# A change to a kernel

A Trainium2 kernel in raw Bass. Each change is traced through the code before it is run; then its result is given, and at the end why.

## The inputs

From the reference program:

~~~python
kernel_name = 'mk_gnn_preln_d1_gnn_r8_3109e3'
_drawn_inputs = setup_inputs
def setup_inputs(seed: int=0):
    np.random.seed(seed)
    _w = jnp.asarray
    def _rec_inputs():
        import jax
        import jax.numpy as jnp
        _gk = jax.random.key(seed)
        x = -0.0003713 + 1 * jax.random.normal(jax.random.fold_in(_gk, 1), (6250, 256), jnp.float32)
        _s = jax.random.randint(jax.random.fold_in(_gk, 2), (100000,), 0, 6250, jnp.int32)
        _d = jax.random.randint(jax.random.fold_in(_gk, 3), (100000,), 0, 6250, jnp.int32)
        _loop = jnp.arange(6250, dtype=jnp.int32)
        src = jnp.concatenate([_s, _d, _loop])
        dst = jnp.concatenate([_d, _s, _loop])
        _o = jnp.argsort(dst, stable=True)
        src = src[_o]
        dst = dst[_o]
        edge_attr_65 = 0.000166551 + 1.00014 * jax.random.normal(jax.random.fold_in(_gk, 11), (206250, 65), jnp.float32)
        return (x, src, dst, edge_attr_65)
    x, src, dst, edge_attr_65 = _rec_inputs()
    def _L0_gnn_setup():
        import jax, jax.numpy as jnp
        import numpy as np
        N_NODES = 6250
        N_EDGES = 100000
        D = 256
        F_EDGE = 64
        LN_EPS = 1e-05
        key = jax.random.key(seed)
        ks = jax.random.split(key, 12)
        s = 0.05
        return {'x': jax.random.normal(ks[0], (N_NODES, D), jnp.float32), 'edge_index': jax.random.randint(ks[1], (2, N_EDGES), 0, N_NODES, jnp.int64), 'edge_attr': jax.random.normal(ks[2], (N_EDGES, F_EDGE + 1), jnp.float32), 'W_e1': jax.random.normal(ks[3], (D, F_EDGE), jnp.float32) * s, 'b_e1': jnp.zeros((D,), jnp.float32), 'W_e2': jax.random.normal(ks[4], (D, D), jnp.float32) * s, 'b_e2': jnp.zeros((D,), jnp.float32), 'W_le': jax.random.normal(ks[5], (D, D), jnp.float32) * s, 'b_le': jnp.zeros((D,), jnp.float32), 'W_g1': jax.random.normal(ks[6], (D, D), jnp.float32) * s, 'b_g1': jnp.zeros((D,), jnp.float32), 'ln_g': jnp.ones((D,), jnp.float32), 'ln_b': jnp.zeros((D,), jnp.float32), 'W_g2': jax.random.normal(ks[7], (D, D), jnp.float32) * s, 'b_g2': jnp.zeros((D,), jnp.float32)}
    _L0_gnn_all = _L0_gnn_setup()
    _L0_gnn_in = {k: v for k, v in _L0_gnn_all.items() if k in ('W_e1', 'b_e1', 'W_e2', 'b_e2', 'W_le', 'b_le', 'W_g1', 'b_g1', 'ln_g', 'ln_b', 'W_g2', 'b_g2')}
    del _L0_gnn_all
    return {'x': x, 'src': src, 'dst': dst, 'edge_attr_65': edge_attr_65, 'L0_gnn_W_e1': _L0_gnn_in['W_e1'], 'L0_gnn_b_e1': _L0_gnn_in['b_e1'], 'L0_gnn_W_e2': _L0_gnn_in['W_e2'], 'L0_gnn_b_e2': _L0_gnn_in['b_e2'], 'L0_gnn_W_le': _L0_gnn_in['W_le'], 'L0_gnn_b_le': _L0_gnn_in['b_le'], 'L0_gnn_W_g1': _L0_gnn_in['W_g1'], 'L0_gnn_b_g1': _L0_gnn_in['b_g1'], 'L0_gnn_ln_g': _L0_gnn_in['ln_g'], 'L0_gnn_ln_b': _L0_gnn_in['ln_b'], 'L0_gnn_W_g2': _L0_gnn_in['W_g2'], 'L0_gnn_b_g2': _L0_gnn_in['b_g2']}
def setup_inputs(seed=0):
    import zlib
    import numpy as np
    out = dict(_drawn_inputs(seed))
    spreads = {'L0_gnn_b_e1': (0.0, 2.0),
     'L0_gnn_b_e2': (0.0, 0.445),
     'L0_gnn_b_le': (0.0, 0.1),
     'L0_gnn_b_g1': (0.0, 2.0),
     'L0_gnn_ln_g': (1.0, 0.2),
     'L0_gnn_ln_b': (0.0, 0.1),
     'L0_gnn_b_g2': (0.0, 0.1)}
    factors = {'edge_attr_65': 4.079, 'L0_gnn_W_e1': 4.893}
    for name, (base, spread) in spreads.items():
        noise = np.random.default_rng([zlib.crc32(name.encode()), seed]).standard_normal(out[name].shape)
        drawn = base * np.exp(spread * noise) if base else spread * noise
        out[name] = jnp.asarray(drawn.astype(out[name].dtype))
    for name, factor in factors.items():
        out[name] = (out[name] * factor).astype(out[name].dtype)
    return out
~~~

## The kernel

This version passes the check below. Parts that the changes do not touch are left out, as marked.

~~~python
import concourse.bass as bass
from concourse import mybir
from contextlib import ExitStack
F32 = mybir.dt.float32
F32R = mybir.dt.float32r
I32 = mybir.dt.int32
ALU = mybir.AluOpType
ACT = mybir.ActivationFunctionType
AX = mybir.AxisListType
N = 6250
E = 206250
D = 256
F = 64
EPS = 1e-05
P = 128
# ... lines 16 to 18 left out
ST = 125
# ... lines 20 to 28 left out
NR = 3
NX = 4
NW = 1
LEAD = 3
NM = 4
FUSE = 7
SPLIT = 9
EDGES = 1
LATE = 8
FIRST = 8
ASIDE = 4
COUNT = 12
OWN = 9
HOLD = 2
NXT = 3
# ... lines 44 to 50 stand in the diff
        tables = nc.dram_tensor("gather_table", [NP, D], F32, kind="Internal").ap()
        aggd = nc.dram_tensor("aggregate_table", [NP + P, D], F32, kind="Internal").ap()
        def sb(name, shape, dt=F32, c=ctx):
# ... lines 54 to 60 stand in the diff
        aggT = sb("aggT", [P, 2, NP])
        w1 = sb("w1", [P, D])
        w1r = sb("w1r", [P, 2, D], F32R)
        wcr = sb("wcr", [P, 2, D], F32R)
        c2r = sb("c2r", [P, D], F32R)
        g1r = sb("g1r", [P, D], F32R)
        g2r = sb("g2r", [P, D], F32R)
        onr = sb("onr", [P, P], F32R)
        eps = sb("eps", [P, 1])
        sidx = sb("sidx", [P, TILES], I32)
        slot = sb("slot", [P, TILES])
        gt = sb("gt", [P, TILES])
        base = sb("base", [P, GROUPS])
        base_i = sb("base_i", [1, GROUPS], I32)
        flag_i = sb("flag_i", [1, 1], I32)
        b1 = sb("b1", [P, 2])
        wc = sb("wc", [P, 2, D])
        c2 = sb("c2", [P, D])
        ble = sb("ble", [P, D])
        lng = sb("lng", [P, 2])
        lnb = sb("lnb", [P, 2])
        wg1 = sb("wg1", [P, 2, D])
        wg2 = sb("wg2", [P, 2, D])
        st = sb("st", [P, NT, 6])
        mv = sb("mv", [P, NT, 2])
        rs = sb("rs", [P, NT])
# ... lines 87 to 94 stand in the diff
            iota_i = sb("iota_i", [P, P], I32, c)
            dst_i = sb("dst_i", [P, TILES], I32, c)
            first_i = sb("first_i", [P, GROUPS], I32, c)
            need_i = sb("need_i", [P, NEED, GU], I32, c)
            need = sb("need", [P, GROUPS], F32, c)
            low2 = sb("low2", [P, 5], F32, c)
            bad = sb("bad", [P, 1], F32, c)
            s_w = sem("s_w", c)
            s_i = sem("s_i", c)
            s_m = sem("s_m", c)
            s_io = sem("s_io", c)
            s_z = sem("s_zp", c)
            s_c = sem("s_c", c)
            s_v = sem("s_v", c)
            s_bad = sem("s_bad", c)
# ... lines 110 to 116 stand in the diff
                (wle[:, :, :], W_leT.rearrange("(k p) n -> p k n", p=P)),
                (bg1[:, :], b_g1[None, :]),
                (lng[:, :], ln_g),
                (lnb[:, :], ln_b),
                (bg2[:, :], b_g2[None, :]),
            ]
            edges = [
                (dst_i[:, 0:FULL], dst_m), (dst_i[0:TAIL, FULL:TILES], dst[FULL * P:E][:, None]),
                (sidx[:, 0:FULL], src_m), (sidx[0:TAIL, FULL:TILES], src[FULL * P:E][:, None]),
                (gt[:, 0:FULL], pol_m), (gt[0:TAIL, FULL:TILES], pol[FULL * P:E][:, None]),
                (first_i[:, :], first[None, :].broadcast_to([P, GROUPS])),
            ]
            def weights(eng):
                for dst_ap, src_ap in loads:
                    eng.dma_start(dst_ap, src_ap).then_inc(s_w, 16)
            def indices(eng):
                eng.wait_ge(s_z, 3)
                for dst_ap, src_ap in edges:
                    eng.dma_start(dst_ap, src_ap).then_inc(s_i, 16)
            def gpsimd(eng):
                eng.memset(dst_i[:, FULL:TILES], 2 * NP).then_inc(s_z, 1)
                eng.memset(sidx[:, FULL:TILES], 0).then_inc(s_z, 1)
                eng.memset(gt[:, FULL:TILES], 0.0).then_inc(s_z, 1)
                eng.memset(ones[:, :], 1.0).then_inc(s_m, 1)
                eng.memset(onr[:, :].bitcast(F32), 1.0).then_inc(s_m, 1)
# ... lines 142 to 152 stand in the diff
                for k in range(2):
                    for m in range(2):
                        eng.matmul(bank[0][:, D * k:D * k + D], we2[:, m, P * k:P * k + P], wle[:, m, :],
                                   start=(m == 0), stop=(m == 1))
                for m in range(2):
                    last = eng.matmul(bank[1][:, 0:D], be2[:, m:m + 1].broadcast_to([P, P]), wle[:, m, :],
                                      start=(m == 0), stop=(m == 1))
# ... lines 160 to 166 stand in the diff
                n[0] += 1
                ins.then_inc(s_v, 1)
                eng.wait_ge(s_v, n[0])
            def vector(eng):
                eng.wait_ge(s_io, 2)
# ... lines 172 to 186 stand in the diff
                link(eng, eng.tensor_copy(c2[:, :], bank[1][:, 0:D]))
                yield
                eng.tensor_copy(c2r[0:1, :], c2[0:1, :])
                link(eng, eng.tensor_copy(wcr[:, 0, :], wc[:, 0, :]))
                eng.tensor_tensor(c2r[32:33, :], c2[0:1, :], c2r[0:1, :].bitcast(F32), ALU.subtract)
                eng.tensor_tensor(wcr[:, 1, :], wc[:, 0, :], wcr[:, 0, :].bitcast(F32),
                                  ALU.subtract).then_inc(s_wt, 1)
                yield
            def slots_and_gates(eng):
                w = 4 * GU
                m = FULL // w
# ... lines 198 to 201 left out
                link(eng, eng.tensor_copy(slot[:, :], dst_i[:, :]))
                link(eng, eng.tensor_scalar(base[:, :], base[:, :], float(TOP), None, ALU.min))
                yield
                eng.tensor_copy(base_i[:, :], base[0:1, :])
                eng.tensor_tensor(sv, bv, sv, ALU.subtract)
                eng.tensor_scalar(slot[:, m * w:TILES], slot[:, m * w:TILES], -1.0, base[:, m:m + 1],
                                  ALU.mult, ALU.add).then_inc(s_sl, 1)
                yield
                link(eng, eng.tensor_scalar(gt[:, :], gt[:, :], 0.0, 1.0, ALU.max, ALU.min))
                yield
                link(eng, eng.tensor_scalar(gt[:, :], gt[:, :], 0.01, None, ALU.add))
                yield
            def aside(eng):
                eng.memset(low2[:, :], 0.0)
                eng.tensor_copy(need[:, 3:GROUPS], need_i[:, :, :].rearrange("p a b -> p (a b)")[:, 0:GROUPS - 3])
                yield
                link(eng, eng.tensor_copy(g1r[0:1, :], bg1[:, :]))
                eng.tensor_tensor(g1r[32:33, :], bg1[:, :], g1r[0:1, :].bitcast(F32), ALU.subtract)
                yield
                link(eng, eng.tensor_copy(g2r[0:1, :], bg2[:, :]))
                eng.tensor_tensor(g2r[32:33, :], bg2[:, :], g2r[0:1, :].bitcast(F32), ALU.subtract).then_inc(s_gb, 1)
                yield
                eng.tensor_reduce(low2[:, 0:1], slot[:, 0:FULL], axis=AX.X, op=ALU.max)
                yield
                link(eng, eng.tensor_tensor(need[:, 3:GROUPS], base[:, 3:GROUPS], need[:, 3:GROUPS], ALU.subtract))
                eng.tensor_reduce(low2[:, 4:5], need[:, 3:GROUPS], axis=AX.X, op=ALU.min)
                yield
                eng.tensor_reduce(low2[:, 1:2], slot[:, 0:FULL], axis=AX.X, op=ALU.min)
                yield
                eng.tensor_copy(low2[0:TAIL, 2:3], slot[0:TAIL, FULL:TILES])
                link(eng, eng.tensor_copy(low2[0:TAIL, 3:4], slot[0:TAIL, FULL:TILES]))
                yield
                link(eng, eng.tensor_scalar(low2[:, 0:4:2], low2[:, 0:4:2], 0.0, None, ALU.is_gt))
                eng.tensor_scalar(low2[:, 4:5], low2[:, 4:5], 0.0, None, ALU.is_lt)
                link(eng, eng.tensor_scalar(low2[:, 1:4:2], low2[:, 1:4:2], float(1 - P), None, ALU.is_lt))
                eng.tensor_reduce(bad[:, 0:1], low2[:, :], axis=AX.X, op=ALU.max).then_inc(s_bad, 1)
                yield
            def flag(eng):
                eng.wait_ge(s_f, 1)
                eng.tensor_copy(flag_i[:, :], bank[6][0:1, D:D + 1]).then_inc(s_fl, 1)
            return {"weights": weights, "indices": indices, "gpsimd": gpsimd, "fuse": fuse, "count_bad": count_bad,
                    "vector": vector, "edges": slots_and_gates, "aside": aside, "flag": flag, "s_i": s_i, "n_i": 16 * len(edges), "s_w": s_w,
                    "n_w": 16 * len(loads)}
        s_x = [sem(f"s_x{i}") for i in range(len(NODE_GROUPS))]
        def nodes(c, tag, s_o1, s_o, again, cx):
# ... lines 247 to 262 left out
            def loads(eng):
                for g, (t, n) in enumerate(NODE_GROUPS[:-1]):
                    eng.dma_start(x_sb[:, t:t + n, :],
                                  x[t * P:(t + n) * P, :].rearrange("(t p) d -> p t d", p=P)).then_inc(s_x[g], 16)
                    if g == 0:
                        eng.dma_start(ble[:, :], b_le[None, :].broadcast_to([P, D])).then_inc(s_bl, 16)
                eng.wait_ge(s_z, 1)
                eng.dma_start(x_sb[0:LAST, NT - 1, :], x[(NT - 1) * P:N, :]).then_inc(s_x[-1], 16)
            def stores(eng):
                for g, (t, n) in enumerate(NODE_GROUPS):
# ... lines 273 to 275 left out
                    yield g
            def vector(eng):
# ... lines 278 to 285 left out
                for s in range(G + 1):
                    if s < G:
                        t, n = NODE_GROUPS[s]
                        eng.wait_ge(s_x[s], 16 * (again + 1))
                        for k in range(t, t + n):
                            last = eng.bn_stats(st[:, k, :], x_sb[:, k, :])
                        last.then_inc(s_st, 1)
                        eng.wait_ge(s_st, s + 1)
                        for k in range(t, t + n):
                            last = eng.bn_aggr(mv[:, k, :], st[:, k, :])
                        last.then_inc(s_ag, 1)
# ... lines 297 to 300 left out
                    yield s
            def scalar(eng):
                def evacuate(g):
                    t, n = NODE_GROUPS[g]
                    eng.wait_ge(s_t, g + 1)
                    for k in range(2):
                        last = eng.copy(aggT[:, k, t * P:(t + n) * P], bank[4 + 2 * (g % 2) + k][:, 0:n * P])
                    last.then_inc(s_e, 1)
                eng.wait_ge(s_id, 3)
                def root(g):
                    t, n = NODE_GROUPS[g]
                    eng.wait_ge(s_ag, g + 1)
                    eng.activation(rs[:, t:t + n], mv[:, t:t + n, 1], ACT.Sqrt, bias=eps[:, 0:1]).then_inc(s_sq, 1)
                root(0)
                for g, (t, n) in enumerate(NODE_GROUPS):
# ... lines 316 to 321 left out
                    for j in range(n):
                        last = eng.activation(h[:, g % 2, j, :], x_sb[:, t + j, :], ACT.Relu,
                                              bias=nb[:, t + j:t + j + 1], scale=rs[:, t + j:t + j + 1])
                    last.then_inc(s_h, 1)
# ... lines 326 to 329 left out
                    yield g
                for g in range(G - HOLD - 1, G):
                    evacuate(g)
            def gpsimd(eng):
# ... lines 334 to 339 left out
                for g, (t, n) in enumerate(NODE_GROUPS):
                    eng.wait_ge(s_h, g + 1)
                    for j in range(n):
                        last = eng.tensor_tensor(x_sb[:, t + j, :], h[:, g % 2, j, :], ble[:, :], ALU.add)
                    last.then_inc(s_hb, 1)
                    yield g
            def tensor(eng):
                eng.wait_ge(s_id, 3)
                for g, (t, n) in enumerate(NODE_GROUPS):
# ... lines 349 to 351 left out
                    for j in range(n):
                        for k in range(2):
                            last = eng.transpose(bank[4 + 2 * (g % 2) + k][:, j * P:j * P + P],
                                                 h[:, g % 2, j, k * P:k * P + P], ident[:, :])
                    last.then_inc(s_t, 1)
                    yield g
            return {"loads": loads, "stores": stores, "vector": vector, "scalar": scalar, "gpsimd": gpsimd,
                    "tensor": tensor, "h": h, "s_e": s_e, "s_hb": s_hb, "s_id": s_id}
        s_oa = sem("s_oa")
        s_o1 = sem("s_o1")
        s_wg = sem("s_wg")
        s_wt = sem("s_wt")
        s_sl = sem("s_sl")
# ... lines 365 to 381 stand in the diff
            eng.dma_start(raw[:, n % NR, :], attr_m[n, :, :]).then_inc(r_load[n % NR], 16)
# ... lines 383 to 394 stand in the diff
                s_ob = sem("s_ob", c)
                b = nodes(c, "b", s_ob, s_ob, 1, c)
                block = c.enter_context(nc.Block())
                @block.sync
                def _(eng):
                    eng.wait_ge(n_o, 16 * NT)
                    b["loads"](eng)
                    for _ in b["stores"](eng):
                        pass
                    eng.wait_ge(s_ob, 16 * len(NODE_GROUPS))
                @block.scalar
# ... lines 406 to 418 left out
                    eng.wait_ge(n_o, 16 * NT)
                    for _ in b["vector"](eng):
                        pass
        def edge_path():
            with ExitStack() as c:
                a = setup(c)
                mhl = sb("mhl", [P, 2, 4, 2, D], F32R, c)
                mh = mhl[:, :, :, 0, :]
                ml = mhl[:, :, :, 1, :]
                with ExitStack() as cx:
                    b = nodes(c, "a", s_o1, s_oa, 0, cx)
# ... lines 430 to 435 stand in the diff
                agw = sb("agw", [P, 2, D], F32, c)
                hn = sb("hn", [P, 2, D], F32, c)
                rt = sb("rt", [P, 2, 2, P], F32, c)
                hx = sb("hx", [P, NX, 4, D], F32, c)
# ... lines 440 to 445 stand in the diff
                r_t = sem("r_t", c)
                r_mh = sem("r_mh", c)
                r_ml = sem("r_ml", c)
                r_oh = sem("r_oh", c)
                r_sg = sem("r_sg", c)
                r_ev = sem("r_ev", c)
                r_es = sem("r_es", c)
                n_x = [sem(f"n_x{i}", c) for i in range(NXT)]
                n_up = sem("n_up", c)
                n_st = sem("n_st", c)
                n_ag = sem("n_ag", c)
                n_sq = sem("n_sq", c)
                n_rs = sem("n_rs", c)
                n_hn = sem("n_hn", c)
                n_tu = sem("n_tu", c)
                n_rt = sem("n_rt", c)
                n_dn = sem("n_dn", c)
                n_y = sem("n_y", c)
# ... lines 464 to 469 stand in the diff
                    return min(GU * (t // 6) + t % 6 + 3, GROUPS - 1)
                def home(t):
                    return LA[0] if t == NT - 1 else SG[after(t) % 2]
                def rows(t):
                    return LAST if t == NT - 1 else P
                def seeds(u):
                    return 2 * (u - 2)
                block = c.enter_context(nc.Block())
                @block.sync
                def _(eng):
                    def x_load(t):
# ... lines 481 to 502 left out
                    for n in range(NR, (UNITS + 1) // 2):
                        eng.wait_ge(r_rl, 2 * (n - NR) + 2)
# ... lines 505 to 522 left out
                    for u in range(UNITS):
                        if u >= NX and u % NW == 0:
                            eng.wait_ge(r_t, 2 * (u + NW - 1 - NX) + 2)
                        if u >= LEAD:
                            eng.wait_ge(r_l2, 2 * (u - LEAD) + 2)
                        for j in range(4):
                            t = 4 * u + j
                            eng.indirect_dma_start(out=hx[:, u % NX, j, :], out_offset=None, in_=tables,
                                                   in_offset=bass.IndirectOffsetOnAxis(ap=sidx[:, t:t + 1], axis=0)
                                                   ).then_inc(r_hx[t % (4 * NX)], 16)
                @block.scalar
                def _(eng):
# ... lines 535 to 544 stand in the diff
                            eng.copy(LB[(2 * u + q) % 4][:, :].rearrange("p (j n) -> p j n", j=2),
                                     c2[:, :].rearrange("p (a n) -> p a n", a=1).broadcast_to([P, 2, D])).then_inc(r_sd, 1)
                    def message_high(u, q):
                        if u >= 2:
                            eng.wait_ge(r_sg, u - 1)
                        eng.wait_ge(r_t, 2 * u + q + 1)
                        eng.activation(mh[:, u % 2, 2 * q:2 * q + 2, :],
                                       LB[(2 * u + q) % 4][:, :].rearrange("p (j n) -> p j n", j=2),
                                       ACT.Relu).then_inc(r_mh, 1)
                    def window_out(g):
                        eng.wait_ge(r_sg, min(GU * g + GU, UNITS))
                        if g >= 2:
                            eng.wait_ge(r_tr, g - 1)
                        eng.copy(agw[:, g % 2, :], SG[g % 2][:, D:2 * D]).then_inc(r_ev, 1)
                    def root(t):
                        eng.wait_ge(n_ag, t + 1)
                        eng.activation(rs[:, t:t + 1], mv[:, t:t + 1, 1], ACT.Sqrt, bias=eps[:, 0:1]).then_inc(n_sq, 1)
                    def lift(t):
                        eng.wait_ge(n_tu, t + 1)
                        if t == 0:
                            eng.wait_ge(a["s_w"], a["n_w"])
                        if t >= 2:
                            eng.wait_ge(n_dn, t - 1)
                        for k in range(2):
                            last = eng.activation(rt[:, t % 2, k, :], home(t)[:, D + k * P:D + k * P + P], ACT.Relu,
                                                  bias=lnb[:, k:k + 1], scale=lng[:, k:k + 1])
                        last.then_inc(n_rt, 1)
                    eng.wait_ge(b["s_id"], 1)
                    eng.activation(rs[:, NT - 1:NT], eps[:, :], ACT.Sqrt)
                    for g in b["scalar"](eng):
                        if g == SPLIT:
# ... lines 576 to 581 stand in the diff
                    hidden_high(1)
                    eng.wait_ge(s_wt, 2)
                    for u in range(UNITS):
                        t = TILE_AFTER.get(u // GU - 1)
                        if u % GU == 6 and t is not None:
                            lift(t)
                        if u + 2 < UNITS:
                            hidden_high(u + 2)
                        message_high(u, 0)
                        message_high(u, 1)
                        if u % GU == 0 and u >= GU:
                            window_out(u // GU - 1)
# ... lines 594 to 597 left out
                        if u + 2 < UNITS:
                            seed(u + 2)
                    root(NT - 3)
                    window_out(GROUPS - 1)
                    lift(NT - 3)
                    root(NT - 2)
                    root(NT - 1)
                    lift(NT - 2)
                    lift(NT - 1)
                @block.vector
                def _(eng):
                    def hidden_low(u):
# ... lines 610 to 618 stand in the diff
                        eng.tensor_tensor(oh[:, u % 3, :, :],
                                          iota[:, :].rearrange("p (a n) -> p a n", a=1).broadcast_to([P, 4, P]),
                                          slot[:, 4 * u:4 * u + 4].rearrange("p (j n) -> p j n", n=1).broadcast_to([P, 4, P]),
                                          ALU.is_equal).then_inc(r_oh, 1)
                    def total(u, q):
                        eng.wait_ge(r_l2, 2 * u + q + 1)
                        for j in range(2):
                            t = 4 * u + 2 * q + j
                            eng.wait_ge(r_hx[t % (4 * NX)], 16 * (t // (4 * NX) + 1))
                            b = LB[(2 * u + q) % 4][:, D * j:D * j + D]
                            last = eng.scalar_tensor_tensor(out=b, in0=b, scalar=gt[:, t:t + 1],
                                                            in1=hx[:, u % NX, 2 * q + j, :],
                                                            op0=ALU.mult, op1=ALU.add)
                        last.then_inc(r_t, 1)
                    def message_low(u):
                        if u >= 2:
                            eng.wait_ge(r_sg, u - 1)
                        for q in range(2):
                            eng.wait_ge(r_mh, 2 * u + q + 1)
                            eng.scalar_tensor_tensor(out=ml[:, u % 2, 2 * q:2 * q + 2, :],
# ... lines 639 to 641 left out
                                                     op0=ALU.max, op1=ALU.subtract).then_inc(r_ml, 1)
# ... lines 643 to 662 left out
                        eng.wait_ge(n_sq, t + 1)
                        eng.reciprocal(rs[:, t:t + 1], rs[:, t:t + 1]).then_inc(n_rs, 1)
                    def norm(t):
                        eng.wait_ge(n_rs, t + 1)
                        if t >= 2:
                            eng.wait_ge(n_tu, t - 1)
                        eng.tensor_scalar(hn[:, t % 2, :], home(t)[:, 0:D], mv[:, t, 0:1], rs[:, t:t + 1],
                                          ALU.subtract, ALU.mult).then_inc(n_hn, 1)
                    def finish(t):
                        eng.wait_ge(n_dn, t + 1)
                        eng.wait_ge(n_x[t % NXT], 16 * (t // NXT + 1))
# ... lines 674 to 680 stand in the diff
                            next(own)
                    for _ in own:
                        pass
                    raw_low(eng, 0)
                    raw_low(eng, 1)
                    own = a["edges"](eng)
                    next(own)
                    next(own)
                    aside = a["aside"](eng)
                    for _ in own:
                        pass
# ... lines 692 to 732 left out
                        stats(t)
                        moments(t)
                    for t in (NT - 2, NT - 1):
                        invert(t)
                        norm(t)
                    finish(NT - 3)
                    finish(NT - 2)
                    finish(NT - 1)
                @block.tensor
                def _(eng):
                    c2w = c2r[:, :].rearrange("p (a n) -> p a n", a=1).broadcast_to([P, 2, D])
# ... lines 744 to 757 stand in the diff
                        if u == 0:
                            eng.wait_ge(s_wt, 2)
                        if u == 1:
                            eng.wait_ge(b["s_e"], len(NODE_GROUPS))
                        for q in range(2):
                            seeded = u >= 2
                            if seeded:
                                eng.wait_ge(r_sd, seeds(u) + q + 1)
                            else:
                                eng.matmul(LB[(2 * u + q) % 4][:, :], onr[:, :], c2w, start=True, stop=False)
                            for j in range(2):
                                o = LB[(2 * u + q) % 4][:, D * j:D * j + D]
                                e0 = (2 * q + j) * P
                                eng.matmul(o, hh[:, u % 2, e0:e0 + P], wcr[:, 0, :], start=False, stop=False,
                                           skip_group_check=seeded)
                                eng.matmul(o, hh[:, u % 2, e0:e0 + P], wcr[:, 1, :], start=False, stop=False,
                                           skip_group_check=seeded)
                                eng.matmul(o, hl[:, u % 2, e0:e0 + P], wcr[:, 0, :], start=False, stop=False,
                                           skip_group_check=seeded)
                                last = eng.matmul(o, hf[:, u % 2, e0:e0 + P], wc[:, 1, :],
                                                  start=False, stop=(j == 1), skip_group_check=seeded)
                            last.then_inc(r_l2, 1)
                    def segment(u):
# ... lines 781 to 789 left out
                        for j in range(4):
                            last = eng.matmul(SG[g % 2][:, :].rearrange("p (i n) -> p i n", i=2), oh[:, u % 3, j, :],
                                              mhl[:, u % 2, j, :, :], start=(u % GU == 0 and j == 0), stop=(ends and j == 3))
                        last.then_inc(r_sg, 1)
                    def window_turn(g):
                        eng.wait_ge(r_es, g + 1)
                        for k in range(2):
                            last = eng.transpose(SG[g % 2][:, D + k * P:D + k * P + P], agw[:, g % 2, k * P:k * P + P], ident[:, :])
                        last.then_inc(r_tr, 1)
                    def up(t, k):
# ... lines 800 to 805 left out
                        last = eng.matmul(home(t)[:, 0:D], aggT[:, k, t * P:t * P + P], wg1[:, k, :], start=False, stop=(k == 1))
                        if k == 1:
                            last.then_inc(n_up, 1)
                    def turn(t):
                        eng.wait_ge(n_hn, t + 1)
                        for k in range(2):
                            last = eng.transpose(home(t)[:, D + k * P:D + k * P + P], hn[:, t % 2, k * P:k * P + P], ident[:, :])
                        last.then_inc(n_tu, 1)
                    def down(t, k):
# ... lines 815 to 817 left out
                        last = eng.matmul(home(t)[:, 0:D], rt[:, t % 2, k, :], wg2[:, k, :], start=False, stop=(k == 1))
                        if k == 1:
                            last.then_inc(n_dn, 1)
# ... lines 821 to 858 left out
        def general_path(tag):
            with ExitStack() as c:
                zz = sb(f"zz{tag}", [P, 2, D], F32, c)
                raw = sb(f"raw{tag}", [F, ST], F32, c)
                pl = sb(f"pol{tag}", [ST, 1], F32, c)
# ... lines 864 to 919 left out
                with nc.Fori(0, NS) as i:
# ... lines 921 to 931 left out
                    with nc.Block() as block:
                        @block.sync
                        def _(eng):
                            e0 = i * ST
                            eng.dma_start(raw[:, :], attrT[1:1 + F, bass.ds(e0, ST)]).then_inc(sl, 16)
                            eng.dma_start(pl[:, :], pol[bass.ds(e0, ST)][:, None]).then_inc(sl, 16)
                            eng.dma_start(si[:, :], src[bass.ds(e0, ST)][:, None]).then_inc(sl, 16)
                            eng.dma_start(di[:, :], dst[bass.ds(e0, ST)][:, None]).then_inc(sl, 16)
                            eng.dma_start(dbi[:, :], dst[bass.ds(e0, ST)][None, :].broadcast_to([ST, ST])).then_inc(sl, 16)
# ... lines 941 to 951 left out
                        def _(eng):
                            eng.wait_ge(sl, 80)
                            for k in range(2):
                                last = eng.matmul(bank[k][:, 0:ST], w1[0:F, k * P:k * P + P], raw[:, :], start=True, stop=True)
                            last.then_inc(s_l1, 1)
                            eng.wait_ge(s_hid, 1)
                            for k in range(2):
                                eng.matmul(bank[2][0:ST, 0:D], hid[:, k, :], wc[:, k, :], start=(k == 0), stop=False)
                            eng.matmul(bank[2][0:ST, 0:D], ones[0:1, 0:ST], c2[0:1, :], start=False, stop=True).then_inc(s_l2, 1)
                            eng.wait_ge(s_ms, 1)
                            eng.matmul(bank[3][0:ST, 0:D], eq[:, :], msr[:, :], start=True, stop=True).then_inc(s_sum, 1)
                        @block.scalar
                        def _(eng):
                            eng.wait_ge(s_l1, 1)
                            for k in range(2):
                                last = eng.activation(hid[:, k, :], bank[k][:, 0:ST], ACT.Relu, bias=b1[:, k:k + 1])
                            last.then_inc(s_hid, 1)
                        @block.vector
                        def _(eng):
                            n = [0]
                            def link(ins):
                                n[0] += 1
                                ins.then_inc(s_v, 1)
                                eng.wait_ge(s_v, n[0])
                            eng.wait_ge(sl, 80)
                            link(eng.tensor_scalar(gate[:, :], pl[:, :], 0.0, 1.0, ALU.max, ALU.min))
                            link(eng.tensor_scalar(gate[:, :], gate[:, :], 0.01, None, ALU.add))
                            link(eng.tensor_copy(df[:, :], di[:, :]))
                            link(eng.tensor_copy(dbf[:, :], dbi[:, :]))
                            link(eng.tensor_scalar(eq[:, :], dbf[:, :], df[:, 0:1], None, ALU.is_equal))
                            link(eng.tensor_tensor(lm[:, :], eq[:, :], low[0:ST, 0:ST], ALU.mult))
                            link(eng.tensor_reduce(cnt[:, :], lm[:, :], axis=AX.X, op=ALU.max))
                            link(eng.tensor_tensor(dl[:, :], tr[0:ST, :], df[:, :], ALU.subtract))
                            link(eng.tensor_tensor(dup[:, :], dl[:, :], cnt[:, :], ALU.mult))
                            link(eng.tensor_tensor(tf[:, :], dup[:, :], df[:, :], ALU.add))
                            link(eng.tensor_copy(ti[:, :], tf[:, :]))
                            eng.wait_ge(s_l2, 1)
                            eng.wait_ge(sg, 16)
                            link(eng.scalar_tensor_tensor(out=msg[:, :], in0=bank[2][0:ST, 0:D], scalar=gate[:, 0:1],
# ... lines 991 to 993 left out
                            eng.tensor_copy(ssum[:, :], bank[3][0:ST, 0:D]).then_inc(s_ss, 1)
# ... lines 995 to 998 left out
                with nc.Block() as block:
# ... lines 1000 to 1006 left out
                    def _(eng):
                        for t in range(NT):
# ... lines 1009 to 1011 left out
                            for k in range(2):
                                last = eng.transpose(bank[t % 2][:, k * P:k * P + P], ag[:, t % 2, k * P:k * P + P], ident[:, :])
                            last.then_inc(s_at, 1)
                    @block.vector
                    def _(eng):
                        for t in range(NT):
                            eng.wait_ge(s_at, t + 1)
                            to = aggT[:, :, t * P:(t + 1) * P]
                            eng.tensor_tensor(to, bank[t % 2][:, 0:2 * P].rearrange("p (k n) -> p k n", k=2), to,
                                              ALU.add).then_inc(s_ad, 1)
        def node_update():
            with ExitStack() as c:
# ... lines 1024 to 1037 left out
                block = c.enter_context(nc.Block())
# ... lines 1039 to 1051 left out
                def _(eng):
                    for t in range(NT):
                        if t >= 1:
                            eng.wait_ge(u_hn, t)
                        eng.matmul(bank[0][:, 0:D], onr[:, :], g1r[:, :], start=True, stop=False)
                        eng.matmul(bank[0][:, 0:D], aggT[:, 0, t * P:t * P + P], wg1[:, 0, :], start=False, stop=False)
                        eng.matmul(bank[0][:, 0:D], aggT[:, 1, t * P:t * P + P], wg1[:, 1, :], start=False,
# ... lines 1059 to 1062 left out
                        for k in range(2):
                            last = eng.transpose(bank[1][:, k * P:k * P + P], hn[:, k * P:k * P + P], ident[:, :])
                        last.then_inc(u_tu, 1)
# ... lines 1066 to 1068 left out
                        eng.matmul(bank[2][:, 0:D], onr[:, :], g2r[:, :], start=True, stop=False)
                        eng.matmul(bank[2][:, 0:D], rt[:, 0, :], wg2[:, 0, :], start=False, stop=False)
                        eng.matmul(bank[2][:, 0:D], rt[:, 1, :], wg2[:, 1, :], start=False, stop=True).then_inc(u_dn, 1)
                @block.scalar
                def _(eng):
                    for t in range(NT):
                        eng.wait_ge(u_ag, t + 1)
                        eng.activation(rs[:, t:t + 1], mv[:, t:t + 1, 1], ACT.Sqrt, bias=eps[:, 0:1]).then_inc(u_sq, 1)
# ... lines 1077 to 1079 left out
                        for k in range(2):
                            last = eng.activation(rt[:, k, :], bank[1][:, k * P:k * P + P], ACT.Relu,
                                                  bias=lnb[:, k:k + 1], scale=lng[:, k:k + 1])
                        last.then_inc(u_rt, 1)
                @block.vector
                def _(eng):
                    for t in range(NT):
                        r = rows(t)
                        eng.wait_ge(u_up, t + 1)
                        eng.bn_stats(st[:, t, :], bank[0][:, 0:D]).then_inc(u_v, 1)
# ... lines 1090 to 1096 left out
                        eng.tensor_scalar(hn[:, :], bank[0][:, 0:D], mv[:, t, 0:1], rs[:, t:t + 1],
                                          ALU.subtract, ALU.mult).then_inc(u_hn, 1)
                        eng.wait_ge(u_dn, t + 1)
                        eng.wait_ge(u_x, 16 * (t + 1))
                        eng.tensor_tensor(xt[0:r, :], bank[2][0:r, 0:D], xt[0:r, :], ALU.add).then_inc(u_y, 1)
# ... lines 1102 to 1106 left out
        with early:
            edge_path()
        crowded = nc.values_load(flag_i[0:1, 0:1], min_val=0, max_val=P)
        with nc.If(crowded > 0):
            nodes_again()
            general_path("b")
            node_update()
        stored()
def kernel(**inputs):
    import numpy as _np
    import concourse.bacc as _bacc
    from concourse import mybir as _mybir
    from concourse.bass_utils import run_bass_kernel_spmd as _run
# ... lines 1120 to 1137 stand in the diff
        ("ln_g", w[p + "ln_g"].reshape(2, P).T), ("ln_b", w[p + "ln_b"].reshape(2, P).T),
        ("W_g2T", _np.ascontiguousarray(w[p + "W_g2"].T)), ("b_g2", w[p + "b_g2"]),
    ]
    nc = _bacc.Bacc("TRN2", target_bir_lowering=False, num_devices=1)
    arrays, args = {}, []
    for name, a in data:
        a = _np.ascontiguousarray(a)
        arrays[f"in_{name}"] = a
        args.append(nc.dram_tensor(f"in_{name}", a.shape, _mybir.dt.from_np(a.dtype), kind="ExternalInput").ap())
    o = nc.dram_tensor("out_0", (N, D), _mybir.dt.float32, kind="ExternalOutput").ap()
    gnn(nc, *args, o)
    r = _run(nc, [arrays], core_ids=[0])
    return r.results[0]["out_0"]
~~~

## The check

Each version is built for the chip and then run in the instruction-level simulator with its race detector on. The run must end, and the outputs must be finite and agree with the reference within bounds. A version can fail by a data race, a semaphore race, a deadlock, NaN or inf, wrong values, a read of memory that it has not written, or a refusal by the build. The simulator fills memory that was never written with NaN and refuses most reads of bytes that still belong to an earlier tile.

## Change 1, to the kernel above

~~~diff
--- before.py
+++ after.py
@@ -44,7 +44,7 @@
 TILE_AFTER = {g: 6 * ((g - 3) // GU) + (g - 3) % GU for g in range(3, GROUPS) if (g - 3) % GU < GU - 1}
 NEED = 8
 NODE_GROUPS = [(4 * g, min(4, NT - 4 * g)) for g in range((NT + 3) // 4)]
-def gnn(nc, x, src, dst, src_m, dst_m, pol_m, pol, first, attrT, attr_m, W_e1T, b_e1, b_e1r, W_e2, b_e2, W_leT, b_le,
+def gnn(nc, x, src, dst, src_m, dst_m, pol_m, pol, first, attrT, attr_m, W_e1T, b_e1, W_e2, b_e2, W_leT, b_le,
         W_g1T, b_g1, ln_g, ln_b, W_g2T, b_g2, out):
     ctx = ExitStack()
     with ctx:
@@ -54,7 +54,9 @@
             return c.enter_context(nc.sbuf_tensor(name, shape, dt))
         def sem(name, c=ctx):
             return c.enter_context(nc.semaphore(name))
-        bank = [ctx.enter_context(nc.psum_tensor(f"bank{i}", [P, 512], F32)) for i in range(8)]
+        pair = ctx.enter_context(nc.psum_tensor("pair", [P, 2, 512], F32))
+        bank = [pair[:, 0, :], pair[:, 1, :]]
+        bank += [ctx.enter_context(nc.psum_tensor(f"bank{i}", [P, 512], F32)) for i in range(2, 8)]
         ident = sb("ident", [P, P])
         ones = sb("ones", [P, P])
         iota = sb("iota", [P, P])
@@ -87,8 +89,6 @@
         def setup(c):
             we2 = sb("we2", [P, 2, D], F32, c)
             wle = sb("wle", [P, 2, D], F32, c)
-            btmp = sb("btmp", [P, D], F32, c)
-            btmr = sb("btmr", [P, D], F32R, c)
             bg1 = sb("bg1", [1, D], F32, c)
             bg2 = sb("bg2", [1, D], F32, c)
             be2 = sb("be2", [P, 2], F32, c)
@@ -110,7 +110,6 @@
             s_f = sem("s_f", c)
             loads = [
                 (w1[0:F, :], W_e1T), (w1[F:P, :], W_e1T),
-                (btmp[0:1, :], b_e1r[None, :]), (btmp[32:33, :], b_e1r[None, :]),
                 (b1[:, :], b_e1),
                 (we2[:, :, :], W_e2.rearrange("(k p) n -> p k n", p=P)),
                 (be2[:, :], b_e2),
@@ -142,11 +141,10 @@
                 eng.memset(c2r[:, :].bitcast(F32), 0.0).then_inc(s_m, 1)
                 eng.memset(g1r[:, :].bitcast(F32), 0.0).then_inc(s_m, 1)
                 eng.memset(g2r[:, :].bitcast(F32), 0.0).then_inc(s_m, 1)
-                eng.memset(w1r[:, 1, :].bitcast(F32), 0.0).then_inc(s_m, 1)
                 eng.iota(iota_i[:, :], pattern=[[1, P]], base=0, channel_multiplier=0).then_inc(s_io, 1)
                 eng.iota(need_i[:, :, :], pattern=[[6 * P, NEED], [P, GU]], base=0, channel_multiplier=0).then_inc(s_io, 1)
                 eng.wait_ge(s_z, 3)
-                eng.wait_ge(s_m, 6)
+                eng.wait_ge(s_m, 5)
                 eng.wait_ge(s_io, 2)
             def fuse(eng):
                 eng.wait_ge(s_w, 16 * len(loads))
@@ -160,7 +158,7 @@
                 last.then_inc(s_c, 1)
             def count_bad(eng):
                 eng.wait_ge(s_bad, 1)
-                eng.wait_ge(s_m, 6)
+                eng.wait_ge(s_m, 5)
                 eng.matmul(bank[6][0:1, D:D + 1], bad[:, 0:1], ones[:, 0:1], start=True, stop=True).then_inc(s_f, 1)
             n = [0]
             def link(eng, ins):
@@ -172,15 +170,10 @@
                 eng.tensor_scalar(iota[:, :], iota_i[:, :], -1.0, None, ALU.mult)
                 yield
                 eng.wait_ge(s_w, 16 * len(loads))
-                eng.wait_ge(s_m, 6)
-                eng.tensor_copy(w1r[0:F, 0, :], w1[0:F, :])
-                eng.tensor_copy(w1r[F:P, 1, :], w1[F:P, :])
-                eng.tensor_copy(w1r[0:1, 1, :], btmp[0:1, :])
-                link(eng, eng.tensor_copy(btmr[32:33, :], btmp[32:33, :]))
-                yield
-                eng.tensor_tensor(w1r[F:P, 0, :], w1[F:P, :], w1r[F:P, 1, :].bitcast(F32), ALU.subtract)
-                eng.tensor_tensor(w1r[32:33, 1, :], btmp[32:33, :], btmr[32:33, :].bitcast(F32),
-                                  ALU.subtract).then_inc(s_wt, 1)
+                eng.wait_ge(s_m, 5)
+                link(eng, eng.tensor_copy(w1r[:, 0, :], w1[:, :]))
+                yield
+                eng.tensor_tensor(w1r[:, 1, :], w1[:, :], w1r[:, 0, :].bitcast(F32), ALU.subtract).then_inc(s_wt, 1)
                 yield
                 eng.wait_ge(s_c, 1)
                 eng.tensor_copy(wc[:, :, :], bank[0][:, :].rearrange("p (k n) -> p k n", k=2))
@@ -365,17 +358,16 @@
         s_gb = sem("s_gb")
         s_fl = sem("s_fl")
         r_load = [sem(f"r_load{i}") for i in range(NR)]
-        r_one = sem("r_one")
         r_rh = sem("r_rh")
         r_rl = sem("r_rl")
         r_l1 = sem("r_l1")
         n_o = sem("n_o")
         early = ExitStack()
-        raw = sb("raw", [P, NR, 1024], F32, early)
-        rhi = sb("rhi", [P, NM, 512], F32R, early)
-        rlo = sb("rlo", [P, NM, 512], F32R, early)
+        raw = sb("raw", [P, NR, 512], F32, early)
+        rhi = sb("rhi", [P, NM, 256], F32R, early)
+        rlo = sb("rlo", [P, NM, 256], F32R, early)
         def part(u):
-            return raw[:, (u // 2) % NR, 512 * (u % 2):512 * (u % 2) + 512]
+            return raw[:, (u // 2) % NR, 256 * (u % 2):256 * (u % 2) + 256]
         def loaded(eng, u):
             eng.wait_ge(r_load[(u // 2) % NR], 16 * ((u // 2) // NR + 1))
         def load_raw(eng, n):
@@ -383,12 +375,12 @@
         def raw_high(eng, u):
             loaded(eng, u)
             if u >= NM:
-                eng.wait_ge(r_l1, 2 * (u - NM) + 2)
+                eng.wait_ge(r_l1, u - NM + 1)
             eng.copy(rhi[:, u % NM, :], part(u)).then_inc(r_rh, 1)
         def raw_low(eng, u):
             loaded(eng, u)
             eng.wait_ge(r_rh, u + 1)
-            eng.tensor_tensor(rlo[F:P, u % NM, :], part(u)[F:P], rhi[F:P, u % NM, :].bitcast(F32),
+            eng.tensor_tensor(rlo[:, u % NM, :], part(u), rhi[:, u % NM, :].bitcast(F32),
                               ALU.subtract).then_inc(r_rl, 1)
         def nodes_again():
             with ExitStack() as c:
@@ -430,6 +422,7 @@
                 hh = sb("hh", [P, 2, 512], F32R, c)
                 hl = sb("hl", [P, 2, 512], F32R, c)
                 hf = sb("hf", [P, 2, 512], F32, c)
+                h0 = sb("h0", [P, 2, 512], F32, c)
                 oh = sb("oh", [P, 3, 4, P], F32R, c)
                 xt = sb("xt", [P, NXT, D], F32, c)
                 sb("apart", [P, D], F32, c)
@@ -440,6 +433,7 @@
                 r_hx = [sem(f"r_hx{i}", c) for i in range(4 * NX)]
                 r_hh = sem("r_hh", c)
                 r_hf = sem("r_hf", c)
+                r_h0 = sem("r_h0", c)
                 r_hl = sem("r_hl", c)
                 r_l2 = sem("r_l2", c)
                 r_sd = sem("r_sd", c)
@@ -464,6 +458,10 @@
                 r_tr = sem("r_tr", c)
                 r_ad = sem("r_ad", c)
                 LA = [bank[0], bank[1]]
+                def feature(k):
+                    return pair[:, :, D * k:D * k + D]
+                def halves(tile):
+                    return tile.rearrange("p (h n) -> p h n", h=2)
                 LB = [bank[2], bank[3], bank[4], bank[5]]
                 SG = [bank[6], bank[7]]
                 def after(t):
@@ -535,10 +533,10 @@
                     def hidden_high(u):
                         if u >= 2:
                             eng.wait_ge(r_l2, 2 * (u - 2) + 2)
-                        eng.wait_ge(r_l1, 2 * u + 1)
-                        eng.activation(hh[:, u % 2, :], LA[0][:, :], ACT.Relu).then_inc(r_hh, 1)
-                        eng.wait_ge(r_l1, 2 * u + 2)
-                        eng.activation(hf[:, u % 2, :], LA[1][:, :], ACT.Relu).then_inc(r_hf, 1)
+                        eng.wait_ge(r_l1, u + 1)
+                        eng.activation(halves(hh[:, u % 2, :]), feature(0), ACT.Relu, bias=b1[:, 0:1]).then_inc(r_hh, 1)
+                        eng.activation(halves(h0[:, u % 2, :]), feature(0), ACT.Relu, bias=b1[:, 0:1]).then_inc(r_h0, 1)
+                        eng.activation(halves(hf[:, u % 2, :]), feature(1), ACT.Relu, bias=b1[:, 1:2]).then_inc(r_hf, 1)
                     def seed(u):
                         eng.wait_ge(r_ml, 2 * (u - 2) + 2)
                         for q in range(2):
@@ -576,6 +574,7 @@
                             for u in range(2):
                                 raw_high(eng, u)
                     eng.wait_ge(s_o1, 16 * FIRST)
+                    eng.wait_ge(a["s_w"], a["n_w"])
                     hidden_high(0)
                     raw_high(eng, 2)
                     raw_high(eng, 3)
@@ -610,9 +609,9 @@
                         if u >= 2:
                             eng.wait_ge(r_l2, 2 * (u - 2) + 2)
                         eng.wait_ge(r_hh, u + 1)
-                        eng.scalar_tensor_tensor(out=hl[:, u % 2, :], in0=LA[0][:, :], scalar=0.0,
-                                                 in1=hh[:, u % 2, :].bitcast(F32),
-                                                 op0=ALU.max, op1=ALU.subtract).then_inc(r_hl, 1)
+                        eng.wait_ge(r_h0, u + 1)
+                        eng.tensor_tensor(hl[:, u % 2, :], h0[:, u % 2, :], hh[:, u % 2, :].bitcast(F32),
+                                          ALU.subtract).then_inc(r_hl, 1)
                     def onehot(u):
                         if u >= 3:
                             eng.wait_ge(r_sg, u - 2)
@@ -674,7 +673,6 @@
                         r = rows(t)
                         eng.tensor_tensor(xt[0:r, t % NXT, :], home(t)[0:r, 0:D], xt[0:r, t % NXT, :],
                                           ALU.add).then_inc(n_y, 1)
-                    eng.memset(rlo[0:F, :, :].bitcast(F32), 1.0).then_inc(r_one, 1)
                     own = a["vector"](eng)
                     for step in b["vector"](eng):
                         if OWN <= step < OWN + 3:
@@ -744,14 +742,15 @@
                     def first_layer(u):
                         eng.wait_ge(r_rl, u + 1)
                         if u == 0:
-                            eng.wait_ge(r_one, 1)
                             eng.wait_ge(s_wt, 1)
+                        if u >= 1:
+                            eng.wait_ge(r_hf, u)
                         for k in range(2):
-                            if u >= 1:
-                                eng.wait_ge(r_hf if k else r_hl, u)
-                            eng.matmul(LA[k][:, :], w1r[:, 0, k * P:k * P + P], rhi[:, u % NM, :], start=True, stop=False)
-                            eng.matmul(LA[k][:, :], w1r[:, 1, k * P:k * P + P], rlo[:, u % NM, :],
-                                       start=False, stop=True).then_inc(r_l1, 1)
+                            for i, (w, r) in enumerate(((0, rhi), (1, rhi), (0, rlo))):
+                                for h in range(2):
+                                    last = eng.matmul(LA[h][:, D * k:D * k + D], w1r[F * h:F * h + F, w, k * P:k * P + P],
+                                                      r[F * h:F * h + F, u % NM, :], start=(i == 0), stop=(i == 2))
+                        last.then_inc(r_l1, 1)
                     def second_layer(u):
                         eng.wait_ge(r_hl, u + 1)
                         eng.wait_ge(r_hf, u + 1)
@@ -1120,18 +1119,16 @@
     w = {k: _np.asarray(v) for k, v in inputs.items()}
     p = "L0_gnn_"
     tiles = (E + 1023) // 1024
-    attr_m = _np.zeros((tiles, P, 1024), _np.float32)
     wide = _np.zeros((F, tiles * 1024), _np.float32)
     wide[:, :E] = w["edge_attr_65"][:, 1:].T
-    attr_m[:, 0:F, :] = wide.reshape(F, tiles, 1024).transpose(1, 0, 2)
-    attr_m[:, F:P, :] = attr_m[:, 0:F, :]
+    attr_m = _np.ascontiguousarray(wide.reshape(F, tiles, 2, 2, 256).transpose(1, 3, 0, 2, 4)).reshape(tiles, P, 512)
     data = [
         ("x", w["x"]), ("src", w["src"]), ("dst", w["dst"]),
         ("src_m", w["src"][:FULL * P].reshape(FULL, P).T), ("dst_m", w["dst"][:FULL * P].reshape(FULL, P).T),
         ("pol_m", w["edge_attr_65"][:FULL * P, 0].reshape(FULL, P).T), ("pol", w["edge_attr_65"][:, 0]),
         ("first", w["dst"][::GE]),
         ("attrT", _np.ascontiguousarray(w["edge_attr_65"].T)), ("attr_m", attr_m),
-        ("W_e1T", _np.ascontiguousarray(w[p + "W_e1"].T)), ("b_e1", w[p + "b_e1"].reshape(2, P).T), ("b_e1r", w[p + "b_e1"]),
+        ("W_e1T", _np.ascontiguousarray(w[p + "W_e1"].T)), ("b_e1", w[p + "b_e1"].reshape(2, P).T),
         ("W_e2", w[p + "W_e2"]), ("b_e2", w[p + "b_e2"].reshape(2, P).T),
         ("W_leT", _np.ascontiguousarray(w[p + "W_le"].T)), ("b_le", w[p + "b_le"]),
         ("W_g1T", _np.ascontiguousarray(w[p + "W_g1"].T)), ("b_g1", w[p + "b_g1"]),
~~~

### Trace

1. Hunks in order.
   - Signature and inputs: `b_e1r` goes, and the `data` list matches.
   - PSUM: `pair` [P,2,512] becomes banks 0 and 1, with `bank2`..`bank7` separate.
   - `setup`: `btmp`, `btmr` and the `w1r` memset go; `s_m` targets go from 6 to 5; `w1r` becomes high and low planes over 128 partitions.
   - Staging: `r_one` goes; `raw`, `rhi` and `rlo` halve; `part` uses 256 columns; `r_l1` is counted once per unit.
   - Edge path: `h0` and `r_h0` are new, with `feature` and `halves`; ScalarE adds the bias `b1` and waits on `s_w`; `hidden_low` reads `h0`.
   - `first_layer`: twelve K=64 matmuls per unit. Host: `attr_m` is repacked.

2. PSUM names. `pair` takes 2*512*4 = 4096 bytes per partition, two banks, plus six others: eight in all. `bank[0]` and `bank[1]` are [P,512] views, so `bank[0][:, D * k:D * k + D]` and `bank[k][:, 0:ST]` still index correctly. No old name `bank0` is needed.

3. Host layout. The axes of `reshape(F, tiles, 2, 2, 256)` are feature, pair tile, unit, half, column. The transpose gives tile, half, feature, unit, column, so partition = 64*half + feature and column = 256*unit + n. Unit 0 reads columns 0:256 and unit 1 reads 256:512, as `part` states. Unit 0, edge 300 sits in half 1, column 44. It lands in `LA[1]` column 44, then through `halves` in column 256+44 = 300 of `hh`. `second_layer` reads it at q=1, j=0, `e0`=256, which is tile 4u+2. The indexing agrees for the last unit too, whose padding columns are zeros from the host.

4. `s_m` count. The remaining memsets are `ones`, `onr`, `c2r`, `g1r` and `g2r`: five. The three printed waits ask for 5, so none starves. `s_wt` still reaches 1 after `w1r` and 2 after `wcr`, and the number of yields in `vector` stays the same.

5. Are the `w1r` bytes complete before use? `w1[0:F]` and `w1[F:P]` both receive `W_e1T`, and the copy waits for all of `s_w`. `link` waits on `s_v` before the subtraction reads plane 0. Plane 1 increments `s_wt`, which `first_layer(0)` waits for. Both SBUF inputs start at partition 0. The three products are high*high, low*high and high*low, which is the split sum. The old bias row is replaced by `bias=b1[:, 0:1]` and `b1[:, 1:2]`; `b1` is feature 128*k+p at [p,k], matching the output partitions of weight columns k*P.

6. Does ScalarE read `b1` too early? `eng.wait_ge(a["s_w"], a["n_w"])` precedes `hidden_high(0)` and demands the full total. Could this new wait close a cycle? `hidden_high(0)` already needed `r_l1`, hence `s_wt`, hence the same total of `s_w`. No new cycle follows.

7. Matmul groups. For k=0, banks 0 and 1 columns 0:256 get i=0,1,2, starting at i=0. Then k=1 starts on columns 256:512 of the same banks. The Trainium skill (PSUM page) says a first matmul clears bits over the whole bank but leaves data; the k=0 groups have had their last addition by then, so the clear costs nothing. Row tiles: h=0 uses partitions 0:64 and bank 0, h=1 uses 64:128 and bank 1. That page warns that two row tiles writing one bank collide; each row tile here keeps its own bank across all k. Operands of each matmul share their start partition, and N=256 fits in a bank.

8. Completion count. `last` is the h=1 matmul with i=2, k=1. The Trainium skill (TensorE page) says matmuls complete in program order, so `r_l1`=u+1 covers both banks. `hidden_high(0)` waits 1, `hidden_high(402)` waits 403. `raw_high(4)` waits `u - NM + 1` = 1, the end of unit 0, which used slot 0 of `rhi`. `raw_low(4)` follows `r_rh`, so the overwrite of `rlo` slot 0 is ordered by the same chain.

9. Reuse of banks 0 and 1. `first_layer(1)` waits `r_hf` >= 1. ScalarE issues `hh`, `h0`, `hf` in a strict FIFO and `hf` is the last reader, so its completion covers the other reads. VectorE no longer reads these banks, so dropping the `r_hl` wait there exposes nothing. For the last node tile `home` is `LA[0]`; `second_layer` of the last unit waits for `r_hf` before it. The startup use, `wc` and `c2` copied from banks 0 and 1, precedes `raw_low(eng, 0)` on VectorE, and `first_layer(0)` waits for `r_rl` >= 1.

10. `h0` slots. Unit 2 rewrites slot 0. `hidden_high(2)` waits `r_l2` >= 2, the end of `second_layer(0)`, which waited `r_hl` >= 1, the read of `h0` slot 0. `hidden_low` waits both `r_hh` and `r_h0`. `halves` gives [P,2,256], and `feature` gives [P,2,256] with a step of 512 elements inside the partition; the skill's advanced page allows one instruction to read several PSUM banks. `hl` = `h0` minus rounded `hh` is the intended remainder.

11. Does shifting the edge buffers over the released node buffers create a race? In 1 KiB units from `hh`: 4+4+4+4 for `hh`, `hl`, `hf`, `h0`, 6 for `oh`, 3 for `xt`, 1 for `apart`, 2 each for `agw`, `hn`, `rt`: 32, then `hx` 16 to reach 48. If `x_sb` is the overlaid buffer, node groups are 4 KiB each, and `16 * FIRST` with `FIRST`=8 frees exactly 32 KiB. `hx` is gathered from the table, which needs the stores. The allocation of `x_sb` and the waits before `oh` and `xt` are left out, so this rests on the printed numbers, which fit exactly.

12. Load recycling. Load n=3 waits `r_rl` >= 2, both halves of raw slot 0. The DMA shape is [P,512] on both sides. Total space falls: 14 KiB less staging and 2 KiB less bias rows, against 4 KiB more for `h0`.

13. Weighing: no printed line leads to a failure. The riskiest new access is the two-bank ScalarE read against the next unit's matmuls, closed by `eng.wait_ge(r_hf, u)`. The residual doubt is the overlay in step 11. The version is expected to pass.

Verdict before the run: it passes the check (chance of passing: 81 in 100).

### Result

The version passed the check. It also gave the right result on a Trainium2 chip.

## Why change 1 passed

A near version failed with a data race:

~~~text
PsumBankConflict: PSUM bank conflict (core 0): Activation READ(pair) and the earlier PE WRITE(pair) both use PSUM bank 0, partitions 0-31, and nothing orders them: the earlier instruction is PE instruction #115 and engine Activation is only synchronized with PE instructions through #110.
Prior Instruction I-25962 :  PE Matmult out=[dt.float32@pair_set+256:[[1024, 128], [1, 256]]] in=[dt.float32r@rlo_set:[[1024, 64], [1, 256]], dt.float32r@w1r_set+128:[[512, 64], [1, 128]]] start_tensor_calc=False stop_tensor_calc=True tile_size=(64, 128) tile_position=(0, 0)  update:S[r_l1]++1
[cut]
~~~

From that version to this one:

~~~diff
--- before.py
+++ after.py
@@ -376,5 +376,5 @@
             loaded(eng, u)
             if u >= NM:
-                eng.wait_ge(r_l1, 4 * (u - NM) + 4)
+                eng.wait_ge(r_l1, u - NM + 1)
             eng.copy(rhi[:, u % NM, :], part(u)).then_inc(r_rh, 1)
         def raw_low(eng, u):
@@ -534,8 +534,7 @@
                         if u >= 2:
                             eng.wait_ge(r_l2, 2 * (u - 2) + 2)
-                        eng.wait_ge(r_l1, 4 * u + 2)
+                        eng.wait_ge(r_l1, u + 1)
                         eng.activation(halves(hh[:, u % 2, :]), feature(0), ACT.Relu, bias=b1[:, 0:1]).then_inc(r_hh, 1)
                         eng.activation(halves(h0[:, u % 2, :]), feature(0), ACT.Relu, bias=b1[:, 0:1]).then_inc(r_h0, 1)
-                        eng.wait_ge(r_l1, 4 * u + 4)
                         eng.activation(halves(hf[:, u % 2, :]), feature(1), ACT.Relu, bias=b1[:, 1:2]).then_inc(r_hf, 1)
                     def seed(u):
@@ -752,6 +751,5 @@
                                     last = eng.matmul(LA[h][:, D * k:D * k + D], w1r[F * h:F * h + F, w, k * P:k * P + P],
                                                       r[F * h:F * h + F, u % NM, :], start=(i == 0), stop=(i == 2))
-                                    if i == 2:
-                                        last.then_inc(r_l1, 1)
+                        last.then_inc(r_l1, 1)
                     def second_layer(u):
                         eng.wait_ge(r_hl, u + 1)
~~~

The tight place is banks 0 and 1. After the change each bank holds columns of both features: `LA[h][:, D * k:D * k + D]` puts k=0 in columns 0:256 and k=1 in 256:512 of the same bank. A ScalarE read of `feature(0)` therefore shares both banks with the k=1 matmuls. The PSUM page's rule is that two engines may not touch one bank and quadrant at once, even at disjoint columns.

This version increments `r_l1` once, on the `last` matmul of the unit, and `hidden_high` waits `r_l1, u + 1`, so all twelve matmuls are complete before the first read. In the other direction `eng.wait_ge(r_hf, u)` holds the next unit's matmuls behind the last of three ScalarE reads.

The near version incremented at each `i == 2` matmul, four per unit, and read `feature(0)` after `4 * u + 2`, when only k=0 was finished. Its message shows this: a ScalarE read of `pair` is synchronized with PE through #110, while PE #115 writes `pair_set+256`, bank 0's k=1 columns, from `rlo` and `w1r_set+128`. The columns are disjoint; the bank is the same. Five instructions separate them, as `i=2, k=0, h=1` to `i=2, k=1, h=0` does.

The trace in hindsight. Steps 8 and 9 decided it: `r_l1` of `u+1` "covers both banks", and `hf` is "the last reader". Step 8 did not say that k=1 shares the banks of the `feature(0)` read, which is why a single count per unit matters; step 7 stated the shared banks only for the accumulation bits. Step 11 rests on left-out allocation and wait lines and on a guess about the overlay; the pass settles that doubt for the checker, and the right chip result shows no harm there.

To carry over. When a PSUM layout is changed so that two accumulation groups share a bank and quadrant, check that another engine's read of the first group is ordered against the second group's matmuls too, whichever of the two waits for the other, even at disjoint columns.
